# A change to a kernel

A Trainium2 kernel in raw Bass. Each change is traced through the code before it is run; then its result is given, and at the end why.

## The inputs

From the reference program:

~~~python
kernel_name = 'mk_dlrm_tower_d1_rec_r8_135d03'
~~~

The reference program's inputs, by name, type and shape:

~~~text
dense_ctx: float32 [1024, 16]
ids: int32 [1024, 50]
tbl_0: float32 [1000, 300]
tbl_1: float32 [12500, 300]
tbl_2: float32 [1000, 300]
tbl_3: float32 [1000, 300]
tbl_4: float32 [1250, 300]
tbl_5: float32 [12500, 300]
tbl_6: float32 [1250, 300]
tbl_7: float32 [1000, 300]
tbl_8: float32 [1250, 300]
tbl_9: float32 [12500, 300]
tbl_10: float32 [1000, 300]
tbl_11: float32 [12500, 300]
tbl_12: float32 [1250, 300]
tbl_13: float32 [1250, 300]
tbl_14: float32 [1250, 300]
tbl_15: float32 [1250, 300]
tbl_16: float32 [1000, 300]
tbl_17: float32 [1000, 300]
tbl_18: float32 [12500, 300]
tbl_19: float32 [1000, 300]
tbl_20: float32 [1000, 300]
tbl_21: float32 [1000, 300]
tbl_22: float32 [1250, 300]
tbl_23: float32 [1000, 300]
tbl_24: float32 [1000, 300]
tbl_25: float32 [1000, 300]
tbl_26: float32 [1250, 300]
tbl_27: float32 [1000, 300]
tbl_28: float32 [12500, 300]
tbl_29: float32 [1000, 300]
tbl_30: float32 [1000, 300]
tbl_31: float32 [1250, 300]
tbl_32: float32 [1000, 300]
tbl_33: float32 [1000, 300]
tbl_34: float32 [1000, 300]
tbl_35: float32 [1250, 300]
tbl_36: float32 [1250, 300]
tbl_37: float32 [1250, 300]
tbl_38: float32 [1000, 300]
tbl_39: float32 [1250, 300]
tbl_40: float32 [1000, 300]
tbl_41: float32 [1250, 300]
tbl_42: float32 [1250, 300]
tbl_43: float32 [1250, 300]
tbl_44: float32 [1000, 300]
tbl_45: float32 [1000, 300]
tbl_46: float32 [1250, 300]
tbl_47: float32 [1250, 300]
tbl_48: float32 [1250, 300]
tbl_49: float32 [1250, 300]
r_label_embedding: float32 [1024, 200, 300]
W_top1: float32 [216, 512]
b_top1: float32 [512]
W_top2: float32 [512, 256]
b_top2: float32 [256]
W_top3: float32 [256, 1]
L0_rec_w1: float32 [300, 8]
L0_rec_b1: float32 [8]
L0_rec_w2: float32 [8, 1]
L0_rec_w3: float32 [300, 8]
L0_rec_b3: float32 [8]
L0_rec_w4: float32 [8, 1]
L0_rec_w5: float32 [600, 300]
L0_rec_b5: float32 [300]
L0_rec_w6: float32 [300, 300]
L0_rec_b6: float32 [300]
L0_rec_w7: float32 [44850, 300]
L0_rec_b7: float32 [300]
L0_rec_w8: float32 [600, 300]
L0_rec_b8: float32 [300]
L0_rec_v: float32 [300, 4]
~~~

## The kernel

This version passes the check below. Parts that the changes do not touch are left out, as marked.

~~~python
from contextlib import ExitStack
import numpy as np
import concourse.bass as bass
from concourse import mybir
F32 = mybir.dt.float32
I32 = mybir.dt.int32
ALU = mybir.AluOpType
ACT = mybir.ActivationFunctionType
AX_X = mybir.AxisListType.X
P = 128
BATCH, FIELDS, EMB, LABELS, RANK, HIDDEN = 1024, 50, 300, 200, 4, 8
CTX, TOP1, TOP2 = 16, 512, 256
TILES = BATCH // P
PAD = float(-2 ** 32 + 1)
DISTANCES = EMB // 2
FINE = 5
COARSE = DISTANCES // FINE
THIRD = P // 3
LEFT = EMB - 2 * P - THIRD
PARTS = [(0, COARSE), (2, 1), (3, COARSE // 3), (1, COARSE)]
PART_AT = [0, 30, 31, 41]
FOLDED = (FINE + 1) // 2
ODD = COARSE * LEFT
PHASE_ROWS = [P, P, 2 * ODD, 3 * THIRD]
UNITS = sum(n for _, n in PARTS)
CHUNKS = UNITS * FINE
STAGGER = PART_AT[3]
STARTS = [UNITS * (t // 2) + STAGGER * (t % 2) for t in range(TILES)]
ENDS = [at + UNITS for at in STARTS]
TOTAL = ENDS[-1]
RING = 3
W7_RING = 4
PLACES = 3
HH = 448
FG = 5
NFG = FIELDS // FG
HALF = 2 * FG
HALVES = NFG
SLAB = 8
SLABS = LABELS // SLAB
SLOTS = 4
X_SLOTS = FIELDS // SLAB
END_SLOTS = X_SLOTS + SLOTS
OUT8 = 2
Z_RING = 3
DIAGS = 10
JUNK = 3
LAB_FIELDS = SLOTS * SLAB
QC, QCN = 120, 2 * EMB // 120
EC, ECN = 100, EMB // 100
ZW = LABELS + CTX
ZC, ZCN = ZW // 2, 2
M1, M2 = TOP1 // P, TOP2 // P
CONSTS, FOLD_CONSTS = 8, 6
CHAIN = 8
HEAD_ABS = 2 * FG
NA = 30
GROUPS = [range(NA), range(NA, FIELDS)]
BY_DVE = [range(22, NA), range(40, FIELDS)]
BY_PE = [range(22), range(NA, 40)]
DVE0 = [2 * len(fields) for fields in BY_DVE]
PE0 = [2 * len(fields) for fields in BY_PE]
CHAIN0 = 16
def active(u):
    return sorted((t for t in range(TILES) if STARTS[t] <= u < ENDS[t]), key=lambda t: t % 2)
def part_of(u):
    return sum(u % UNITS >= at for at in PART_AT) - 1
def part_count(u):
    return u // UNITS * len(PARTS) + part_of(u)
def phase_of(u):
    return PARTS[part_of(u)][0], u % UNITS - PART_AT[part_of(u)]
def rows_of(u):
    return PHASE_ROWS[phase_of(u)[0]]
def chunks_of(u):
    return FOLDED if phase_of(u)[0] == 2 else FINE
CHUNKS_IN_ROUND = sum(chunks_of(u) for u in range(UNITS))
def chunks_before(u):
    return u // UNITS * CHUNKS_IN_ROUND + sum(chunks_of(v) for v in range(u % UNITS))
def shifts_of(u):
    return FOLDED if phase_of(u)[0] == 2 else FINE
def fills_of(u):
    return (shifts_of(u) + 1) // 2
def begins_part(u):
    return u % UNITS in PART_AT
def fills_up_to(u):
    return sum(fills_of(v) for v in range(u + 1) if begins_part(v))
def slots_of(u):
    slots = [t % 2 for t in active(u)]
    return slots[0], len(slots)
def hh_at(t):
    return t % 2 * 2 + t // 2 % 2
def gathers(t):
    return 16 * FG * (t // 2 + 1)
def wsums_before(t):
    return sum(DVE0) + (t - 1) * 2 * FIELDS if t else 0
COST = {"dots": 40, "wsums": 45, "slab": 32, "mask": 15, "normalise": 8, "pooled": 9}
CROSS, UNIT, GATHER, LOAD_W7, LOAD_SLAB = (0, 8, 14), (0, 29, 57), 70, 20, 33
FIRST_CROSS, GATHERED, FIRST_GATHER, PACE = 45, -230, 63, 75
def plan():
    before, items, tail = [], [[] for _ in range(TOTAL)], []
    pool_ticks, loads = {}, [(0, "w7", u) for u in range(W7_RING)]
    dots = [("dots", t, h) for t in range(1, TILES) for h in range(HALVES)]
    rest = [item for t in range(1, TILES) for item in
            [("mask", t, 0), ("normalise", t, 0)] + [("wsums", t, h) for h in range(HALVES)] + [("pooled", t, 0)]]
    slabs = [("slab", t, s) for t in range(TILES) for s in range(SLABS)]
    now = c = abs_tick = normalise_at = 0
    mask_at = {}
    begun, ended = {}, {-1: FIRST_CROSS, -2: 0, -3: 0}
    landed, weighed, slab_end, slab_ready, switch = {}, {}, [], {}, None
    gather_end = GATHERED
    for t, j in [(1, j) for j in range(NFG)] + [(2, j) for j in range(LAB_FIELDS // FG)]:
        gather_end += FIRST_GATHER
        landed[t, j] = gather_end + 20
    def slot_free(n):
        if switch is not None and n >= switch:
            if n < switch + X_SLOTS:
                return weighed[TILES - 1, HALVES - 1]
            return slab_end[n - END_SLOTS]
        return slab_end[n - SLOTS] if n >= SLOTS else weighed.get((1, HALVES - 1), 1e9)
    while c < TOTAL or len(slab_end) < len(slabs):
        u, nslab, due, held = c - 1, len(slab_end), 1e9, False
        if c < TOTAL:
            due = FIRST_CROSS if c < 2 else begun[c - 2] + 0.45 * UNIT[len(active(c - 2))]
            held = bool(rest) and c > STARTS[rest[0][1]] - 8
            if now >= due and not held:
                now = max(now, ended[c - RING]) + CROSS[len(active(c))]
                begun[c] = max(ended[c - 1], now + 15)
                ended[c] = begun[c] + UNIT[len(active(c))]
                if c + W7_RING < TOTAL:
                    loads.append((ended[c], "w7", c + W7_RING))
                c += 1
                continue
        here = before if c == 0 else items[u] if c < TOTAL else tail
        item, at = None, 1e9
        if rest:
            item, at = rest[0], 0
            kind, t, h = item
            if (kind == "mask" and u < mask_at.get(t, 1e9) or kind == "normalise" and u < normalise_at
                    or kind == "pooled" and t > 1 and u < STARTS[t - 1] - 4):
                at = due
        if dots and dots[0][1] <= rest[0][1] + 1:
            when = landed.get(dots[0][1:], 1e9)
            if dots[0][1] == rest[0][1] or at > now and when <= now:
                item, at = dots[0], when
        slab, slab_at = None, 1e9
        if nslab < len(slabs):
            slab = slabs[nslab]
            if nslab not in slab_ready and slot_free(nslab) < 1e9:
                free = slot_free(nslab)
                loads.append((free, "slab", nslab))
                slab_ready[nslab] = max(free + 45, slab_ready.get(nslab - 1, 0) + LOAD_SLAB
                                        + LOAD_W7 * (c < TOTAL))
            slab_at = slab_ready.get(nslab, 1e9)
            if c < TOTAL and u < ENDS[slab[1]] + 4:
                slab_at = max(slab_at, due)
        wanted = max(0, (u - UNITS - 4) * PACE // 100)
        urgent = False
        if item:
            left = sum(COST[kind] for kind, t, _ in dots + rest if t == rest[0][1])
            urgent = held or left > (STARTS[rest[0][1]] - 9 - u) * (UNIT[2] - CROSS[2]) * 0.8
        if item and at <= now and (urgent or nslab >= wanted or slab_at > now):
            pass
        elif slab and slab_at <= now and (nslab < wanted + 4 or c == TOTAL):
            item = slab
        elif not (item and at <= now):
            now = min(when for when in (1e9 if held else due, at, slab_at) if when > now)
            continue
        here.append(item)
        kind, t, h = item
        now += COST[kind]
        if kind == "slab":
            slab_end.append(now)
            continue
        if kind == "dots":
            dots.pop(0)
            for n in range(h * FG, (h + 1) * FG):
                if t > 1 or n >= HEAD_ABS:
                    abs_tick = max(abs_tick + 1, (u + 1) * FINE)
                    pool_ticks.setdefault(abs_tick, []).append(("abs", t, n))
            if h == HALVES - 1:
                pool_ticks.setdefault((u + 1) * FINE + 1, []).append(("exp_scores", t, 0))
                mask_at[t] = max(u + 1, abs_tick // FINE + 1)
            continue
        rest.pop(0)
        assert u <= STARTS[t] - 8, (item, u)
        if kind == "mask":
            pool_ticks.setdefault((u + 1) * FINE, []).append(("exp_softmax", t, 0))
            normalise_at = u + 2
        if kind == "wsums":
            weighed[t, h] = now
            if t + 1 < TILES and (t + 1, h) not in landed:
                gather_end = max(gather_end, now) + GATHER
                landed[t + 1, h] = gather_end + 25
        if kind == "pooled" and t == TILES - 1:
            switch = (nslab + 2 * SLOTS - 1) // SLOTS * SLOTS
    loads.sort(key=lambda load: load[0])
    return before, items, tail, pool_ticks, [load[1:] for load in loads], switch
BEFORE, ITEMS, TAIL, POOL_TICKS, LOADS, SWITCH = plan()
LABELLED = {item[1]: u for u in range(TOTAL) for item in ITEMS[u] if item[::2] == ("slab", SLABS - 1)}
BY_POOL = [(TILES - 1) * SLABS + s for s in range(1, SLABS, 3)]
TAIL = [(kind, t, s) for kind, t, s in TAIL if t * SLABS + s not in BY_POOL]
assert all((kind, t * SLABS + s) != ("slab", n) for n in BY_POOL for u in ITEMS for kind, t, s in u)
ROWS_OF = {"dots": HALF, "slab": SLAB}
ROWS_BEFORE, _rows = {}, JUNK
for _item in [("dots", 0, h) for h in range(HALVES)] + BEFORE + [i for u in ITEMS for i in u] + TAIL:
    ROWS_BEFORE[_item] = _rows
    _rows += ROWS_OF.get(_item[0], 0)
def slab_slot(n):
    if n < SWITCH:
        return n % SLOTS, n // SLOTS + 1
    turn, slot = divmod(n - SWITCH + SLOTS, END_SLOTS)
    return slot, turn + (SWITCH // SLOTS if slot < SLOTS else 1)
def schedule():
    at = {}
    for u in range(1, TOTAL):
        if begins_part(u):
            first = u - (9 if phase_of(u)[0] == 2 else 5)
            for n in range(fills_of(u)):
                at[(first + n) * FINE + 2] = ("fill", u, n)
    for t in range(TILES):
        if t:
            at[(STARTS[t] - 7) * FINE + 2] = ("qt", t, 0)
            at[(STARTS[t] - 6) * FINE + 2] = ("h", t, 0)
        if ENDS[t] < TOTAL:
            at[ENDS[t] * FINE + 4] = ("f7t", t, 0)
            at[ENDS[t] * FINE + 8] = ("out8", t, 0)
    late = []
    tops = ("zt", "h1", "h2", "y")
    for t in range(TILES):
        tick = (LABELLED.get(t, TOTAL) + 1) * FINE + 2
        taken = sorted(at)
        while any(tick - 4 < k < tick + 19 for k in taken):
            tick += 1
        if tick + 16 > TOTAL * FINE:
            late.append(t)
            continue
        for n, name in enumerate(tops):
            at[tick + 4 * n] = (name, t, 0)
    end = [("f7t", TILES - 1, 0), ("out8", TILES - 1, 0)] + [(name, t, 0) for t in late for name in tops]
    copies = {}
    for tick, (name, of, n) in sorted(at.items()):
        if name == "f7t":
            copies.setdefault(tick - 2, []).append(("f7s", of, 0))
        if name == "fill" and phase_of(of)[0] >= 2:
            copies.setdefault(tick - 2, []).append(("dup", of, n))
        copies.setdefault(tick + (2 if name == "fill" else 3), []).append((name, of, n))
    return at, end, copies
BURSTS, END_BURSTS, COPIES = schedule()
def dlrm_tower(nc, ids, tables, labels, ctx_in, w_score, b_rep, w5, w6, b7_in, w7, w8a_in, w8b,
               v_i, v_j, top1, bias1, top2, bias2, top3, ident_in, y_out):
    with ExitStack() as ctx:
        def sb(name, shape, dt=F32):
            return ctx.enter_context(nc.sbuf_tensor(name, shape, dt))
        def ps(name, shape):
            return ctx.enter_context(nc.psum_tensor(name, shape, F32))
        def sem(name):
            return ctx.enter_context(nc.semaphore(name))
        ident = sb("ident", [P, P])
        w5_sb = sb("w5_sb", [QC + 1, QCN, EMB])
        w68 = sb("w68", [EC + 1, ECN, EMB])
        w8_sb = sb("w8_sb", [EC + 1, ECN, EMB])
        top1_sb = sb("top1_sb", [ZC, ZCN, TOP1])
        bias1_sb = sb("bias1_sb", [P, M1])
        top2_sb = sb("top2_sb", [P, M1, TOP2])
        bias2_sb = sb("bias2_sb", [P, M2])
        top3_sb = sb("top3_sb", [P, M2])
        pads = sb("pads", [P, FIELDS])
        g_all = sb("g_all", [P, CHUNKS])
        score_b = sb("score_b", [P, 2])
        ids_sb = sb("ids_sb", [P, TILES, FIELDS], I32)
        x = sb("x", [P, FIELDS, EMB])
        absum = sb("absum", [P, 2, FIELDS])
        columns = sb("columns", [P, 7, 2])
        top, ntop, exsum, rsum, top_a, exsum_a, factor = (columns[:, i, :] for i in range(7))
        score = sb("score", [P, 2, 2, FIELDS])
        empty = sb("empty", [P, FIELDS], I32)
        ex = sb("ex", [P, 2, FIELDS])
        qa = sb("qa", [P, 2, 2, EMB])
        q = sb("q", [P, 2 * EMB])
        hh = sb("hh", [P, 4, HH])
        fine = sb("fine", [P, PLACES, FINE, 2 * P])
        dup = sb("dup", [P, 2, 2, P])
        picked = sb("picked", [P, RING, 2, P])
        prod = sb("prod", [P, RING, FINE, 2 * P])
        w7_sb = sb("w7_sb", [P, W7_RING, FINE * EMB])
        out8 = sb("out8", [P, OUT8, EMB])
        big = sb("big", [P, 2 * ECN * P])
        small = sb("small", [P, EMB])
        qt = big[:, 0:QCN * P]
        f7t, ht = (big[:, n * ECN * P:(n + 1) * ECN * P] for n in range(2))
        ones = big[96:P, (QCN - 1) * P:2 * ECN * P]
        h1t = big[:, 0:M1 * P]
        f7s = small[:, 0:EMB]
        zt = small[0:ZC, 0:ZCN * P]
        h2t = small[:, 0:M2 * P]
        diag = fine[:, PLACES - 1].rearrange("p m b -> p (m b)")[:, 0:DIAGS * P].rearrange(
            "p (d b) -> p d b", d=DIAGS)
        lab = sb("lab", [P, SLOTS * SLAB, EMB])
        lab_flat = lab[:].rearrange("p k e -> p (k e)")
        at = [0]
        def early(rows, *dims):
            n = int(np.prod(dims))
            at[0] += n
            view = lab_flat[0:rows, LAB_FIELDS * EMB - at[0]:LAB_FIELDS * EMB - at[0] + n]
            return view.rearrange("p (a b) -> p a b", a=dims[0]) if len(dims) == 2 else view
        score_w = early(HIDDEN, 2, EMB + 1)
        score_v = early(HIDDEN, 2, P)
        w6t = early(EC, ECN, EMB + 1)
        w8a = early(EC, ECN, EMB)
        b7 = early(EC + 1, ECN, EC + 1)
        junk = sb("junk", [P, JUNK, EMB], mybir.dt.bfloat16)
        waste = sb("waste", [P, 2, EMB], mybir.dt.bfloat16)
        z = sb("z", [P, Z_RING, ZW])
        context = sb("context", [P, TILES, CTX])
        acc = ps("acc", [P, 3, 512])
        coarse = ps("coarse", [P, 2, 512])
        misc = ps("misc", [P, 512])
        heads = ps("heads", [P, 2, 512])
        score_consts = sem("score_consts")
        fold_consts = sem("fold_consts")
        g_consts = sem("g_consts")
        ident_loaded = sem("ident_loaded")
        consts = sem("consts")
        filled = sem("filled")
        g_ready = sem("g_ready")
        ids_loaded = sem("ids_loaded")
        first_ids = sem("first_ids")
        gathered = [[sem(f"gathered{parity}_{j}") for j in range(NFG)] for parity in range(2)]
        abs_done = sem("abs_done")
        rows_done = sem("rows_done")
        exp1_done = sem("exp1_done")
        chain = sem("chain")
        ntop_ready = sem("ntop_ready")
        exp2_done = sem("exp2_done")
        wsum_done = sem("wsum_done")
        diag_ready = sem("diag_ready")
        diag_used = sem("diag_used")
        first_sums = sem("first_sums")
        factor_ready = sem("factor_ready")
        q_ready = sem("q_ready")
        cross_ready = sem("cross_ready")
        w7_loaded = [sem(f"w7_loaded{i}") for i in range(W7_RING)]
        picked_ready = sem("picked_ready")
        half_picked = sem("half_picked")
        coarse_ready = sem("coarse_ready")
        fine_ready = sem("fine_ready")
        chunk_ready = sem("chunk_ready")
        unit_used = sem("unit_used")
        pe_step = sem("pe_step")
        copied = sem("copied")
        out8_ready = sem("out8_ready")
        slab_loaded = [sem(f"slab_loaded{i}") for i in range(END_SLOTS)]
        y_stored = sem("y_stored")
        multiplied = sem("multiplied")
        sums_done = sem("sums_done")
        copy_ready = sem("copy_ready")
        context_ready = sem("context_ready")
        v_rows = prod[:].rearrange("p r m b -> p (r m b)")[:, 0:2 * CHUNKS * RANK].rearrange(
            "p (two n) -> p two n", two=2)
        label_rows = labels.rearrange("(t p) k e -> t p (k e)", p=P)
        def row_of(t, n):
            return lab[:, n, :] if t == 1 and n < LAB_FIELDS else x[:, n, :]
        def slab_place(slot):
            if slot < SLOTS:
                return lab[:, slot * SLAB:(slot + 1) * SLAB, :]
            return x[:, (slot - SLOTS) * SLAB:(slot - SLOTS + 1) * SLAB, :]
        row8 = heads[:, :, EMB + 1:EMB + 1 + EMB // 2]
        def hh_cols(u, start, *tail):
            tiles = active(u)
            cols = hh[:, bass.ds(hh_at(tiles[0]), 1), bass.ds(start, 1)]
            step = hh_at(tiles[-1]) - hh_at(tiles[0])
            return bass.AP(tensor=cols.tensor, offset=cols.offset,
                           ap=[list(cols.ap[0]), [max(step, 1) * HH, len(tiles)]]
                           + [list(dim) for dim in tail])
        HEAD_BURSTS = [("qt", 0, 0), ("h", 0, 0)] + [("fill", 0, n) for n in range(fills_of(0))]
        steps_in_order = HEAD_BURSTS + [BURSTS[tick] for tick in sorted(BURSTS)] + END_BURSTS
        Z_TURNED = {t: 3 + steps_in_order.index(("zt", t, 0)) for t in range(TILES)}
        Q_TURNED = {t: 3 + steps_in_order.index(("qt", t, 0)) for t in range(TILES)}
        class Steps:
            def __init__(self):
                self.pe = self.copied = self.fine = self.out8 = 0
            def copy(self, name, u, n):
                if name == "fill":
                    self.fine += 1
                elif name == "out8":
                    self.out8 += 1
                elif name == "dup":
                    self.copied += (1 + (phase_of(u)[0] == 2)) * len(range(2 * n, min(2 * n + 2, shifts_of(u))))
                else:
                    self.copied += {"f7s": 1, "qt": 2, "h": 2, "f7t": 2, "zt": 1, "h1": M1, "h2": M2,
                                    "y": 1}[name]
        block = ctx.enter_context(nc.Block())
        @block.sync
        def _(sp):
            sp.dma_start(ids_sb[:, 0, :], ids[0:P, :]).then_inc(first_ids, 16)
            sp.dma_start(score_w, w_score).then_inc(score_consts, 16)
            sp.dma_start(score_v, b_rep).then_inc(score_consts, 16)
# ... lines 398 to 410 left out
            for kind, n in LOADS:
                if kind == "w7":
                    if n >= W7_RING:
                        sp.wait_ge(unit_used, n - W7_RING + 1)
                    width = chunks_of(n) * EMB
                    sp.dma_start(w7_sb[:, n % W7_RING, 0:width], w7[n % UNITS][:, 0:width]
                                 ).then_inc(w7_loaded[n % W7_RING], 16)
                    continue
                slot, _ = slab_slot(n)
                t, s = divmod(n, SLABS)
                if n < SLOTS:
                    sp.wait_ge(wsum_done, wsums_before(1) + 2 * SLAB * (n + 1))
                elif SWITCH <= n < SWITCH + X_SLOTS:
                    sp.wait_ge(wsum_done, wsums_before(TILES))
                else:
                    held = n - SLOTS if n < SWITCH else n - END_SLOTS
                    if held in BY_POOL:
                        sp.wait_ge(sums_done, SLAB * (BY_POOL.index(held) + 1))
                    else:
                        sp.wait_ge(rows_done, ROWS_BEFORE["slab", held // SLABS, held % SLABS] + SLAB)
                sp.dma_start(slab_place(slot).rearrange("p k e -> p (k e)"),
                             label_rows[t, :, s * SLAB * EMB:(s + 1) * SLAB * EMB]
                             ).then_inc(slab_loaded[slot], 16)
        @block.gpsimd
        def _(pool):
# ... lines 436 to 438 left out
            def gather(t, n):
                pool.indirect_dma_start(
                    out=row_of(t, n), out_offset=None, in_=tables[n],
                    in_offset=bass.IndirectOffsetOnAxis(ap=ids_sb[:, t, n:n + 1], axis=0)
                ).then_inc(gathered[t % 2][n // FG], 16)
# ... lines 444 to 453 left out
            for t in range(2, TILES):
                for n in range(FIELDS):
                    if t > 2 and n % FG == 0 or t == 2 and n >= LAB_FIELDS and (n == LAB_FIELDS or n % FG == 0):
                        pool.wait_ge(wsum_done, wsums_before(t - 1) + 2 * FG * (n // FG + 1))
                    gather(t, n)
# ... lines 459 to 465 left out
            for n in BY_POOL:
                slot, loads = slab_slot(n)
                pool.wait_ge(slab_loaded[slot], 16 * loads)
                pool.tensor_tensor(slab_place(slot), slab_place(slot), row8, ALU.mult).then_inc(multiplied, 1)
        @block.vector
        def _(dve):
# ... lines 472 to 477 left out
            def make_g():
                dve.wait_ge(g_consts, 32)
                dve.tensor_tensor(v_rows[:, 0, :], v_rows[:, 0, :], v_rows[:, 1, :],
                                  ALU.mult).then_inc(g_ready, 1)
                dve.wait_ge(g_ready, 1)
                dve.tensor_reduce(g_all[:], v_rows[:, 0, :].rearrange("p (n r) -> p n r", r=RANK),
                                  AX_X, ALU.add).then_inc(g_ready, 1)
            def row(count, in0, in1, out, parts=1):
                dve.wait_ge(rows_done, count - JUNK + 1)
                unused = junk[:, count % JUNK, :]
                if parts > 1:
                    unused, in0 = (v.rearrange("p (h e) -> p h e", h=parts) for v in (unused, in0))
                dve.scalar_tensor_tensor(unused, in0, 1.0, in1, ALU.mult, ALU.mult,
                                         accum_out=out).then_inc(rows_done, 1)
            def dots(t, half):
                dve.wait_ge(gathered[t % 2][half], gathers(t))
                for i in range(HALF):
                    n, head = (half * HALF + i) // 2, i % 2
                    row(ROWS_BEFORE["dots", t, half] + i, row_of(t, n), heads[:, head, 0:EMB],
                        score[:, t % 2, head, n:n + 1])
            def then(t, k):
                dve.wait_ge(chain, CHAIN0 + (t - 1) * CHAIN + k)
            def mask(t):
                dve.wait_ge(abs_done, FIELDS * (t + 1))
                dve.tensor_scalar(empty[:], absum[:, t % 2, :], 0.0, None, ALU.is_equal).then_inc(chain, 1)
                dve.wait_ge(exp1_done, 2 * (t + 2))
                then(t, 1)
                dve.memset(rsum, 0.0).then_inc(chain, 1)
                for head in range(2):
                    dve.copy_predicated(score[:, t % 2, head, :], empty[:], pads[:]).then_inc(chain, 1)
                then(t, 4)
                dve.tensor_reduce(top, score[:, t % 2], AX_X, ALU.max).then_inc(chain, 1)
                then(t, 5)
                dve.tensor_scalar(ntop, top, -1.0, None, ALU.mult).then_inc(ntop_ready, 1)
            def normalise(t):
                dve.wait_ge(exp2_done, 2 * (t + 2))
                dve.reciprocal(rsum, exsum).then_inc(chain, 1)
                then(t, 6)
                for head in range(2):
                    dve.tensor_scalar(ex[:, head, :], ex[:, head, :], rsum[:, head:head + 1], None,
                                      ALU.mult).then_inc(chain, 1)
                then(t, 8)
            def weigh(t, k, n, head, part):
                if k < 4:
                    dve.tensor_scalar(part, row_of(t, n), ex[:, head, n:n + 1], None,
                                      ALU.mult).then_inc(wsum_done, 1)
                else:
                    dve.wait_ge(wsum_done, wsums_before(t) + k - 3)
                    dve.scalar_tensor_tensor(part, row_of(t, n), ex[:, head, n:n + 1], part,
                                             ALU.mult, ALU.add).then_inc(wsum_done, 1)
            def wsums(t, half):
                for k in range(half * HALF, (half + 1) * HALF):
                    weigh(t, k, k // 2, k % 2, qa[:, k // 2 % 2, k % 2, :])
            def pooled(t):
                dve.wait_ge(wsum_done, wsums_before(t + 1))
                dve.wait_ge(pe_step, Q_TURNED[t - 1])
                dve.tensor_tensor(q[:].rearrange("p (h e) -> p h e", h=2), qa[:, 0], qa[:, 1],
                                  ALU.add).then_inc(q_ready, 1)
                dve.wait_ge(q_ready, t + 1)
            def first_top(group, top, before):
                fields = GROUPS[group]
                lo, hi = fields[0], fields[-1] + 1
                dve.wait_ge(abs_done, hi)
                dve.tensor_scalar(empty[:, lo:hi], absum[:, 0, lo:hi], 0.0, None,
                                  ALU.is_equal).then_inc(chain, 1)
                dve.wait_ge(exp1_done, 2 * (group + 1))
                dve.wait_ge(chain, before + 1)
                for head in range(2):
                    dve.copy_predicated(score[:, 0, head, lo:hi], empty[:, lo:hi],
                                        pads[:, lo:hi]).then_inc(chain, 1)
                dve.wait_ge(chain, before + 3)
                dve.tensor_reduce(top, score[:, 0, :, lo:hi], AX_X, ALU.max).then_inc(chain, 1)
                dve.wait_ge(chain, before + 4)
            def first_group():
                dve.memset(columns[:, 2:4, :], 0.0).then_inc(chain, 1)
                first_top(0, top_a, 1)
                dve.tensor_scalar(ntop, top_a, -1.0, None, ALU.mult).then_inc(ntop_ready, 1)
            def weigh_first(i):
                n, head = BY_DVE[0][i // 2], i % 2
                if i == 0:
                    dve.wait_ge(exp2_done, 2)
                part = qa[:, i // 2 % 2, head, :]
                if i < 4:
                    dve.tensor_scalar(part, x[:, n, :], ex[:, head, n:n + 1], None,
                                      ALU.mult).then_inc(wsum_done, 1)
                else:
                    dve.wait_ge(wsum_done, i - 3)
                    dve.scalar_tensor_tensor(part, x[:, n, :], ex[:, head, n:n + 1], part,
                                             ALU.mult, ALU.add).then_inc(wsum_done, 1)
            def second_group():
# ... lines 568 to 570 left out
                dve.wait_ge(exp2_done, 2)
                dve.tensor_scalar(ntop, top, -1.0, None, ALU.mult).then_inc(ntop_ready, 1)
                dve.wait_ge(wsum_done, DVE0[0])
                dve.tensor_tensor(qa[:, 0], qa[:, 0], qa[:, 1], ALU.add).then_inc(first_sums, 1)
# ... lines 575 to 582 left out
                for head in range(2):
                    dve.tensor_scalar(ex[:, head, NA:FIELDS], ex[:, head, NA:FIELDS], rsum[:, head:head + 1],
                                      None, ALU.mult).then_inc(chain, 1)
                dve.tensor_tensor(factor, factor, rsum, ALU.mult).then_inc(chain, 1)
                dve.wait_ge(chain, 16)
                dve.wait_ge(first_sums, 1)
                sums = [qa[:, 1], q[:].rearrange("p (h e) -> p h e", h=2)]
                for i in range(DVE0[1]):
                    n, head = BY_DVE[1][i // 2], i % 2
                    part = sums[i // 2 % 2][:, head, :]
                    if i < 4:
                        dve.tensor_scalar(part, x[:, n, :], ex[:, head, n:n + 1], None,
                                          ALU.mult).then_inc(wsum_done, 1)
                    else:
                        dve.wait_ge(wsum_done, DVE0[0] + i - 3)
                        dve.scalar_tensor_tensor(part, x[:, n, :], ex[:, head, n:n + 1], part,
# ... lines 599 to 612 left out
            def cross(u):
# ... lines 614 to 623 left out
                dve.tensor_tensor(prod[0:rows, u % RING, 0:chunks, slot * P:(slot + n) * P],
                                  fine[0:rows, part_count(u) % PLACES, 0:chunks, slot * P:(slot + n) * P],
                                  window, ALU.mult).then_inc(cross_ready, 1)
            def slab(t, s):
                if s == 0:
                    dve.wait_ge(out8_ready, t + 1)
                    if t == 0:
                        dve.wait_ge(consts, 16 * CONSTS)
                    if t:
                        dve.wait_ge(rows_done, ROWS_BEFORE["slab", t - 1, SLABS - 1] + SLAB)
                    if t >= Z_RING:
                        dve.wait_ge(pe_step, Z_TURNED[t - Z_RING])
# ... lines 636 to 639 left out
                    dve.wait_ge(copy_ready, t + 1)
                slot, loads = slab_slot(t * SLABS + s)
                dve.wait_ge(slab_loaded[slot], 16 * loads)
                for k in range(SLAB):
                    row(ROWS_BEFORE["slab", t, s] + k, slab_place(slot)[:, k, :], row8,
                        z[:, t % Z_RING, s * SLAB + k:s * SLAB + k + 1], 2)
            def take(items):
                for kind, t, n in items:
                    if kind == "dots":
                        dots(t, n)
# ... lines 650 to 655 left out
                    elif kind == "pooled":
                        pooled(t)
                    elif kind == "slab":
                        slab(t, n)
            for half in range(HALVES):
                dots(0, half)
# ... lines 662 to 675 left out
        def _(pe):
            steps = Steps()
            def done(ins):
                ins.then_inc(pe_step, 1)
                steps.pe += 1
            def after_copies():
                pe.wait_ge(copied, steps.copied)
                if steps.fine:
                    pe.wait_ge(fine_ready, steps.fine)
                if steps.out8:
                    pe.wait_ge(out8_ready, steps.out8)
            def turn_coarse(u):
                pe.wait_ge(picked_ready, u + 1)
                if phase_of(u)[0] == 2:
                    pe.wait_ge(half_picked, u // UNITS + 1)
                if u >= 2:
                    pe.wait_ge(cross_ready, u - 1)
                rows = rows_of(u)
                for t in active(u):
                    last = pe.transpose(coarse[0:rows, u % 2, t % 2 * P:(t % 2 + 1) * P],
                                        picked[:, u % RING, t % 2, 0:rows], ident[:])
                last.then_inc(coarse_ready, 1)
            def turn_fine(u, n):
                phase, _ = phase_of(u)
                rows = PHASE_ROWS[phase]
                for m in range(2 * n, min(2 * n + 2, shifts_of(u))):
                    for t in active(u):
                        dst = misc[0:rows, (m % 2 * 2 + t % 2) * P:(m % 2 * 2 + t % 2 + 1) * P]
                        if phase < 2:
                            start = (EMB, P)[phase] - m
                            last = pe.transpose(dst, hh[:, hh_at(t), start:start + P], ident[:])
                        else:
                            last = pe.transpose(dst, dup[:, m % 2, t % 2, 0:rows], ident[:])
                done(last)
            def scratch(t):
                return acc[:, t % 3, :]
            def turn_q(t):
                pe.wait_ge(q_ready, t + 1)
                for c in range(QCN):
                    dst = scratch(t)[0:QC, c * P:(c + 1) * P] if c < 4 else misc[0:QC, 0:P]
                    last = pe.transpose(dst, q[:, c * QC:(c + 1) * QC], ident[:])
                done(last)
            def make_h(t):
                dst = scratch(t)[:, 0:EMB]
                for c in range(QCN):
                    rows = QC + (c == QCN - 1)
                    last = pe.matmul(dst, qt[0:rows, c * P:(c + 1) * P], w5_sb[0:rows, c, :],
                                     start=c == 0, stop=c == QCN - 1)
                done(last)
            def turn_f7(t):
                for c in range(ECN):
                    pe.transpose(scratch(t)[0:EC, c * P:(c + 1) * P], f7s[:, c * EC:(c + 1) * EC], ident[:])
                for c in range(ECN):
                    last = pe.transpose(misc[0:EC, c * P:(c + 1) * P],
                                        hh[:, hh_at(t), c * EC:(c + 1) * EC], ident[:])
                done(last)
            def make_out8(t):
                dst = scratch(t)[:, 0:EMB]
                for c in range(ECN):
                    pe.matmul(dst, f7t[0:EC, c * P:(c + 1) * P], w8_sb[0:EC, c, :], start=c == 0, stop=False)
                for c in range(ECN):
                    rows = EC + (c == ECN - 1)
                    last = pe.matmul(dst, ht[0:rows, c * P:(c + 1) * P], w68[0:rows, c, :],
                                     start=False, stop=c == ECN - 1)
                done(last)
            def turn_z(t):
                pe.wait_ge(rows_done, ROWS_BEFORE["slab", t, SLABS - 1] + SLAB)
                pe.wait_ge(context_ready, t + 1)
                if t == TILES - 1:
                    pe.wait_ge(sums_done, SLAB * len(BY_POOL))
                for c in range(ZCN):
                    last = pe.transpose(misc[0:ZC, c * P:(c + 1) * P], z[:, t % Z_RING, c * ZC:(c + 1) * ZC], ident[:])
                done(last)
            def make_h1(bank):
                for m in range(M1):
                    for c in range(ZCN):
                        last = pe.matmul(acc[:, bank, m * P:(m + 1) * P], top1_sb[:, c, m * P:(m + 1) * P],
                                         zt[:, c * P:(c + 1) * P], start=c == 0, stop=c == ZCN - 1)
                done(last)
            def make_h2():
                for m in range(M2):
                    for c in range(M1):
                        last = pe.matmul(misc[:, m * P:(m + 1) * P], top2_sb[:, c, m * P:(m + 1) * P],
                                         h1t[:, c * P:(c + 1) * P], start=c == 0, stop=c == M1 - 1)
                done(last)
            def make_y():
                for c in range(M2):
                    last = pe.matmul(misc[0:1, 0:P], top3_sb[:, c:c + 1], h2t[:, c * P:(c + 1) * P],
                                     start=c == 0, stop=c == M2 - 1)
                done(last)
            def burst(name, of, n, bank):
                if name == "f7t":
                    steps.copy("f7s", of, n)
                if name == "fill" and phase_of(of)[0] >= 2:
                    steps.copy("dup", of, n)
                after_copies()
# ... lines 772 to 797 left out
            for m in range(ECN):
                cols = EC + (m == ECN - 1)
                for c in range(ECN):
                    last = pe.matmul(acc[0:cols, m, 0:EMB], w6t[:, c, m * EC:m * EC + cols], w8a[:, c, :],
                                     start=c == 0, stop=m < ECN - 1 and c == ECN - 1)
            for c in range(ECN):
                rows = EC + (c == ECN - 1)
# ... lines 805 to 808 left out
            pe.wait_ge(copied, steps.copied)
            for group, sums in enumerate((acc[:, 1:3], coarse)):
                for i in range(PE0[group]):
                    n, head = BY_PE[group][i // 2], i % 2
# ... lines 813 to 822 left out
            for u in range(TOTAL):
                rows, chunks, tiles = rows_of(u), chunks_of(u), active(u)
                pe.wait_ge(w7_loaded[u % W7_RING], 16 * (u // W7_RING + 1))
                for m in range(FINE):
                    if m < chunks:
                        pe.wait_ge(chunk_ready, chunks_before(u) + m + 1)
                        for t in tiles:
                            last = pe.matmul(acc[:, t % 3, 0:EMB],
                                             prod[0:rows, u % RING, m, t % 2 * P:(t % 2 + 1) * P],
                                             w7_sb[0:rows, u % W7_RING, m * EMB:(m + 1) * EMB],
                                             start=u == STARTS[t] and m == 0,
                                             stop=u == ENDS[t] - 1 and m == chunks - 1)
                        if m == chunks - 1:
                            last.then_inc(unit_used, 1)
                    if m == 0 and u + 2 < TOTAL:
                        turn_coarse(u + 2)
                    if u * FINE + m in BURSTS:
# ... lines 840 to 844 left out
        def _(act):
            steps = Steps()
            def turned():
                steps.pe += 1
                act.wait_ge(pe_step, steps.pe)
            def copy(out, in_, func=ACT.Copy, **kw):
                act.activation(out, in_, func, **kw).then_inc(copied, 1)
            def pick_window(u):
# ... lines 853 to 857 left out
                elif phase == 2:
                    cols = hh_cols(u, 2 * P + THIRD + 1, [FINE, COARSE], [1, LEFT])
                    half = out[:, :, ODD:2 * ODD].rearrange("p t (k n) -> p t k n", k=COARSE)
                    out = out[:, :, 0:ODD].rearrange("p t (k n) -> p t k n", k=COARSE)
                else:
                    cols = hh_cols(u, 2 * P + 3 * FINE * k + 1, [FINE, 3], [1, THIRD])
                    out = out[:, :, 0:3 * THIRD].rearrange("p t (k n) -> p t k n", k=3)
# ... lines 865 to 869 left out
            def repeat_fine(u, n):
                phase, _ = phase_of(u)
                slot, tiles = slots_of(u)
                start, width = ((2 * P + THIRD, LEFT), (2 * P, THIRD))[phase - 2]
                times = (COARSE, 3)[phase - 2]
                for m in range(2 * n, min(2 * n + 2, shifts_of(u))):
                    cols = hh_cols(u, start - m, [0, times], [1, width])
                    copy(dup[:, m % 2, slot:slot + tiles, 0:times * width].rearrange(
                        "p t (k n) -> p t k n", k=times), cols)
                    if phase == 2:
                        copy(dup[:, m % 2, slot:slot + tiles, ODD:2 * ODD].rearrange(
                            "p t (k n) -> p t k n", k=times), hh_cols(u, start - FOLDED - m, [0, times], [1, width]))
            def copy_fine(u, n):
                rows = rows_of(u)
                slot, tiles = slots_of(u)
                ms = range(2 * n, min(2 * n + 2, shifts_of(u)))
                made = misc[0:rows, 0:len(ms) * 2 * P].rearrange("p (m b) -> p m b", b=2 * P)
                act.activation(fine[0:rows, part_count(u) % PLACES, ms[0]:ms[-1] + 1,
                                    slot * P:(slot + tiles) * P],
                               made[:, :, slot * P:(slot + tiles) * P], ACT.Copy).then_inc(fine_ready, 1)
            def respond(name, of, n, bank):
# ... lines 891 to 894 left out
                elif name == "dup":
                    repeat_fine(of, n)
                else:
                    turned()
                if name == "fill":
# ... lines 900 to 910 left out
                elif name == "out8":
                    if of >= OUT8:
                        act.wait_ge(rows_done, ROWS_BEFORE["slab", of - OUT8, SLABS - 1] + SLAB)
                    act.activation(out8[:, of % OUT8, :], acc[:, of % 3, 0:EMB],
                                   ACT.Copy).then_inc(out8_ready, 1)
# ... lines 916 to 933 left out
            def sum_abs(t, n):
                act.wait_ge(gathered[t % 2][n // FG], gathers(t))
                if FIELDS * t + n >= 2:
                    act.wait_ge(abs_done, FIELDS * t + n - 1)
                act.activation(waste[:, n % 2, :], row_of(t, n), ACT.Abs,
                               accum_out=absum[:, t % 2, n:n + 1]).then_inc(abs_done, 1)
            def sum_rows(n):
                act.wait_ge(multiplied, n + 1)
                slot, _ = slab_slot(BY_POOL[n])
                for k in range(SLAB):
                    column = BY_POOL[n] % SLABS * SLAB + k
                    product = slab_place(slot)[:, k, :]
                    act.activation(product, product, ACT.Copy,
                                   accum_out=z[:, (TILES - 1) % Z_RING, column:column + 1]).then_inc(sums_done, 1)
            def exp_scores(t, fields=range(FIELDS)):
                act.wait_ge(rows_done, ROWS_BEFORE["dots", t, fields[-1] // FG] + HALF)
                for head in range(2):
                    scores = score[:, t % 2, head, fields[0]:fields[-1] + 1]
                    act.activation(scores, scores, ACT.Exp,
                                   bias=score_b[:, head:head + 1]).then_inc(exp1_done, 1)
            def exp_softmax(t):
                act.wait_ge(ntop_ready, t + 2)
                for head in range(2):
                    act.activation(ex[:, head, :], score[:, t % 2, head, :], ACT.Exp,
                                   bias=ntop[:, head:head + 1],
                                   accum_out=exsum[:, head:head + 1]).then_inc(exp2_done, 1)
            def exp_first(group):
# ... lines 961 to 967 left out
                for head in range(2):
                    act.activation(ex[:, head, lo:hi], score[:, 0, head, lo:hi], ACT.Exp,
                                   bias=ntop[:, head:head + 1],
                                   accum_out=(exsum if group else exsum_a)[:, head:head + 1]
                                   ).then_inc(exp2_done, 1)
            def make_diags(group, some):
                for i in some:
                    n, head = BY_PE[group][i // 2], i % 2
                    k = sum(PE0[:group]) + i
                    if k >= DIAGS:
                        act.wait_ge(diag_used, k - DIAGS + 1)
                    act.activation(diag[:, k % DIAGS, :], ident[:], ACT.Copy,
                                   scale=ex[:, head, n:n + 1]).then_inc(diag_ready, 1)
# ... lines 981 to 983 left out
            def abs_group(j):
                for n in range(j * FG, (j + 1) * FG):
                    sum_abs(0, n)
# ... lines 987 to 1000 left out
            late = range(NA // FG, NFG)
            for i, j in enumerate(late):
                make_diags(0, range(PE0[0] * i // (len(late) + 1), PE0[0] * (i + 1) // (len(late) + 1)))
                abs_group(j)
# ... lines 1005 to 1023 left out
            for u in range(TOTAL):
# ... lines 1025 to 1027 left out
                for m in range(FINE):
                    if m < chunks_of(u):
                        chunk = prod[0:rows, u % RING, m, slot * P:(slot + n) * P]
                        pair = u % UNITS * FINE + m
                        act.activation(chunk, chunk, ACT.Copy,
                                       scale=g_all[0:rows, pair:pair + 1]).then_inc(chunk_ready, 1)
                    if m == 1 and u + RING < TOTAL:
                        pick_window(u + RING)
                    tick = u * FINE + m
# ... lines 1037 to 1046 left out
            for name, of, n in END_BURSTS:
                if name == "zt":
                    for summed in range(*((2, len(BY_POOL)) if of == TILES - 1 else (0, 2))):
                        sum_rows(summed)
                respond(name, of, n, TILES % 3)
# ... lines 1052 to 1065 left out
_OUT = ((BATCH, 1), "float32")
def kernel(**inputs):
    import concourse.bacc as _bacc
    from concourse.bass_utils import run_bass_kernel_spmd as _run
    a = {k: np.asarray(v) for k, v in inputs.items()}
    lo, hi, once = pair_order()
    row_of = lo * EMB - lo * (lo + 1) // 2 - lo - 1 + hi
    w7 = np.zeros((UNITS, FINE, P, EMB), np.float32)
    w7[once] = a["L0_rec_w7"][row_of[once]]
    w7 = w7.transpose(0, 2, 1, 3)
    def pair_rows(idx):
        out = np.zeros((UNITS, FINE, P, RANK), np.float32)
        out[once] = a["L0_rec_v"][idx[once]]
        return out.transpose(2, 0, 1, 3).reshape(P, -1)
    def split(w, rows):
        return w.reshape(-1, rows, w.shape[-1]).transpose(1, 0, 2)
    def columns(b, rows):
        return b.reshape(-1, rows).T
    def with_row(w, b):
        out = np.zeros((w.shape[0] + 1, *w.shape[1:]), np.float32)
        out[:-1], out[-1, -1] = w, b
        return out
    b7 = np.zeros((EC + 1, ECN, EC + 1), np.float32)
    b7[:EC, :, EC] = columns(a["L0_rec_b7"], EC)
    b7[EC, ECN - 1, EC] = 1.0
    w_score = np.stack([np.concatenate([a["L0_rec_w1"], a["L0_rec_b1"][None]]).T,
                        np.concatenate([a["L0_rec_w3"], a["L0_rec_b3"][None]]).T], 1)
    v_score = np.stack([np.repeat(a["L0_rec_w2"], P, 1), np.repeat(a["L0_rec_w4"], P, 1)], 1)
    arrays = {
# ... lines 1095 to 1098 left out
        "w5": with_row(split(a["L0_rec_w5"], QC), a["L0_rec_b5"]),
        "w6t": split(np.concatenate([a["L0_rec_w6"].T, a["L0_rec_b6"][:, None]], 1), EC), "b7": b7,
        "w7": w7.reshape(UNITS, P, -1),
        "w8a": split(a["L0_rec_w8"][:EMB], EC),
        "w8b": with_row(split(a["L0_rec_w8"][EMB:], EC), a["L0_rec_b8"]),
# ... lines 1104 to 1111 left out
    for name, array in arrays.items():
        array = np.ascontiguousarray(array)
        sent[f"in_{name}"] = array
        aps[name] = nc.dram_tensor(f"in_{name}", array.shape, mybir.dt.from_np(array.dtype),
                                   kind="ExternalInput").ap()
    shape, dtype = _OUT
    y = nc.dram_tensor("out_y", shape, mybir.dt.from_np(np.dtype(dtype)), kind="ExternalOutput").ap()
    g = aps
    dlrm_tower(nc, g["ids"], [g[f"tbl_{n}"] for n in range(FIELDS)], g["labels"], g["ctx"],
               g["w_score"], g["v_score"], g["w5"], g["w6t"], g["b7"], g["w7"],
               g["w8a"], g["w8b"], g["v_i"], g["v_j"], g["top1"], g["bias1"],
               g["top2"], g["bias2"], g["top3"], g["ident"], y)
    return _run(nc, [sent], core_ids=[0]).results[0]["out_y"]
~~~

## The check

Each version is built for the chip and then run in the instruction-level simulator with its race detector on. The run must end, and the outputs must be finite and agree with the reference within bounds. A version can fail by a data race, a semaphore race, a deadlock, NaN or inf, wrong values, a read of memory that it has not written, or a refusal by the build. The simulator fills memory that was never written with NaN and refuses most reads of bytes that still belong to an earlier tile. The race detector takes semaphore waits and drains, with what follows from them, as order. Queue order serves between TensorE's matmuls and transposes, except in the row-tile case below; on another engine it does not order a compute instruction's write after an earlier compute instruction's read, whatever the distance. It also counts as data races, when nothing orders them, two engines on one PSUM bank and 32-partition quadrant, reads included; two matmuls from different row tiles of one tiling mode into one bank and quadrant; and two Pool instructions in which different Q7 cores both read or both write the same 16 partitions, the cores being counted from each operand's start partition. A wait on an engine's compute instruction covers its earlier compute instructions. Most reads of SBUF or PSUM bytes last written under another tensor's name are refused, padding included.

## Change 1, to the kernel above

~~~diff
--- before.py
+++ after.py
@@ -95,6 +95,7 @@
     return sum(DVE0) + (t - 1) * 2 * FIELDS if t else 0
 COST = {"dots": 40, "wsums": 45, "slab": 32, "mask": 15, "normalise": 8, "pooled": 9}
 CROSS, UNIT, GATHER, LOAD_W7, LOAD_SLAB = (0, 8, 14), (0, 29, 57), 70, 20, 33
+FIRST_SLABS = 58
 FIRST_CROSS, GATHERED, FIRST_GATHER, PACE = 45, -230, 63, 75
 def plan():
     before, items, tail = [], [[] for _ in range(TOTAL)], []
@@ -147,7 +148,8 @@
             slab = slabs[nslab]
             if nslab not in slab_ready and slot_free(nslab) < 1e9:
                 free = slot_free(nslab)
-                loads.append((free, "slab", nslab))
+                apart = UNIT[2] * (nslab - switch) if switch is not None and nslab < switch + X_SLOTS else 0
+                loads.append((free + apart, "slab", nslab))
                 slab_ready[nslab] = max(free + 45, slab_ready.get(nslab - 1, 0) + LOAD_SLAB
                                         + LOAD_W7 * (c < TOTAL))
             slab_at = slab_ready.get(nslab, 1e9)
@@ -193,8 +195,12 @@
                 landed[t + 1, h] = gather_end + 25
         if kind == "pooled" and t == TILES - 1:
             switch = (nslab + 2 * SLOTS - 1) // SLOTS * SLOTS
-    loads.sort(key=lambda load: load[0])
-    return before, items, tail, pool_ticks, [load[1:] for load in loads], switch
+    loads = [load[1:] for load in sorted(loads, key=lambda load: load[0])]
+    early = [("slab", n) for n in range(SLOTS)]
+    loads = [load for load in loads if load not in early]
+    for n in range(SLOTS):
+        loads.insert(loads.index(("w7", FIRST_SLABS + 2 * n)), early[n])
+    return before, items, tail, pool_ticks, loads, switch
 BEFORE, ITEMS, TAIL, POOL_TICKS, LOADS, SWITCH = plan()
 LABELLED = {item[1]: u for u in range(TOTAL) for item in ITEMS[u] if item[::2] == ("slab", SLABS - 1)}
 BY_POOL = [(TILES - 1) * SLABS + s for s in range(1, SLABS, 3)]
~~~

### Trace

1. Hunks.
- `FIRST_SLABS = 58`: a new constant.
- `apart`: shifts the sort time of slab loads once `switch` is set. It touches the order of the SP queue, not `slab_ready`.
- The end of `plan`: slabs 0 to 3 are removed and re-inserted before `("w7", 58 + 2 * n)`. This touches the `lab` slots, `slab_loaded` and `w7_loaded`.

2. Does the DVE or Pool plan move? `slab_ready[nslab] = max(free + 45, ...)` uses `free`, not `free + apart`. `items`, `pool_ticks` and `switch` therefore come out as before, and so do `ROWS_BEFORE`, `BY_POOL` and `slab_slot`. Only the order of `LOADS` changes.

3. Are the inserts well formed? UNITS = 30+1+10+30 = 71, and STARTS = 0, 41, 71, 112, 142, 183, 213, 254. TOTAL is 325. w7 entries exist for 0 to 324, so `index` finds 58, 60, 62 and 64. Each slab tuple occurs once, because the `slab_ready` guard prevents a second append, so each slot keeps its load count.

4. Can slab 0 block SP before w7 58? It waits on `wsum_done >= wsums_before(1) + 16`. The plan asserts `u <= STARTS[t] - 8`, so the tile 1 sums lie in items up to u = 33. w7 57 was issued after `unit_used >= 54`. PE can reach unit 54 only after crosses beyond 33, so the sums are done. Slab 3 (before w7 64) waits for 64 more sums, which are also done.

5. Do slabs 0 to 3 come too late? `slab(0, 0)` waits for `out8_ready >= 1`, from the burst at tick 71*5+8 = 363, in unit 72. The DVE thus cannot use slab 0 before cross 72. SP issues slab 3 after w7 63, which needs `unit_used >= 60`. Nothing in units up to 60 needs a slab, so no cycle forms. Slab 4 is sorted by `slab_end[0]`, after those w7 entries, so the order within a slot holds.

6. Are the overwritten bytes free? Slab n < 4 covers `lab` fields 8n to 8n+7, and its wait still covers `2 * SLAB * (n + 1)` weighted sums. The ACT Abs reads of those rows precede `mask(1)` through `abs_done`, and the sums follow it. Delay removes no order.

7. x slots, nslab = switch to switch+5: `apart` is 0, 57, 114, 171, 228, 285. The wait stays `wsums_before(TILES)`. `switch` is at least nslab+4 at the moment of pooling. Before slab switch+5 the DVE has at least nine slabs of 32 plus the crosses between them, more than 285 time units. The w7 loads ahead of it in SP order belong to units reached before that, so no cycle forms.

8. What of nslab < switch? The condition has no lower bound, so `57 * (nslab - switch)` is negative. At pooling, `switch = (nslab + 7) // 4 * 4`, and nslab itself already has its load. Slab nslab+1 gets -171, -342, -285 or -228 for nslab mod 4 = 0, 1, 2, 3. Later slabs get 57 less each.

9. Can such an early entry block SP for ever? Slab n waits for `rows_done` of slab n-4, in items of some unit u. Cross u needs the coarse turn made in PE unit u-2, after its `w7_loaded` wait. The w7 load u-2 is sorted at `ended[u-6]`. With the plan's figures a slab often ends near `ended[u-2] + 15`.
- Shift 171: SP place near `ended[u-5] + 15`, after w7 u-2. It closes.
- Shift 228: near `ended[u-6] + 15`, still after, by a small margin.
- Shift 285 or 342: before w7 u-2, which closes a cycle SP -> DVE slab -> cross -> PE -> w7 load.

10. Which residue holds? It depends on nslab at `pooled(7)`, a result of a greedy run of several hundred steps with `wanted`, `urgent` and `held`. The bounds are u between 209 and 246 and nslab somewhat above 100. The residue cannot be formed by hand. Units stretched by DVE overload move `ended[u-6]` further back and widen the margin.

11. Slab order: an entry with shift a precedes the load of slab n-4 only if four slabs took less than a. The nominal pace of 0.75 per unit gives 304, so 171, 228 and 285 are clear and 342 is not. With a normal order, each SP wait on a slot counts a finished use, and `slab_loaded` has one load in flight per slot, as the Trainium skill's "DMA: Bandwidth & Descriptors" asks.

12. Weighing. Data and semaphore orders are untouched, since every load keeps its own wait. The only fault possible is a deadlock from the negative `apart` under two of the four residues. The riskiest new access is the early slot of slab nslab+1. Its wait `ROWS_BEFORE[...] + SLAB` keeps the bytes safe, and the place of w7 u-2 decides progress. The forecast leans narrowly to a pass, with deadlock as the alternative.

Verdict before the run: it passes the check (chance of passing: 56 in 100).

### Result

The version deadlocked.

~~~text
DeadlockException: Deadlock detected!
simulate(): machine quiescent with 17 timeline(s) still parked — deadlock:
  Core 0: PE waits for SP, SP waits for DVE, DVE waits for PE.
  Core 0: PE is stuck at I-15081 (EventSemaphore, just before kernel.py:836): w7_loaded2 (Sem144) is 912 and must be >= 928. SP I-743 (DMACopy, kerne
~~~

## Trying a fix

Steps 8 and 9 found this fault: 928 is 16 * 58, so PE lacks `w7_loaded` for unit 230, inside step 10's range. SP likely holds that load behind a slab below `switch`, moved forward by negative `apart`. The message is cut in SP's line. The shift needs a lower bound.

~~~diff
--- before.py
+++ after.py
@@ -149,5 +149,6 @@
             if nslab not in slab_ready and slot_free(nslab) < 1e9:
                 free = slot_free(nslab)
-                apart = UNIT[2] * (nslab - switch) if switch is not None and nslab < switch + X_SLOTS else 0
+                apart = (UNIT[2] * (nslab - switch)
+                         if switch is not None and switch <= nslab < switch + X_SLOTS else 0)
                 loads.append((free + apart, "slab", nslab))
                 slab_ready[nslab] = max(free + 45, slab_ready.get(nslab - 1, 0) + LOAD_SLAB
~~~

Slabs below `switch`, slabs 0 to 3 apart, return to the sort time of their freed slot, as in the passing kernel, and the six x slots keep their spacing of 0 to 285. Each of those six waits only for the weighted sums of the last tile, so a later place cannot hold w7 loads back. The remaining risk is slab `switch + 5`, placed only just before the DVE needs it or before a lab load that waits for it; nine slabs of 32 already exceed 285. Chance of passing: 90 in 100.

The patched version passed the check.

The run confirms that the deadlock goes when slabs below `switch` get no shift; the patched version was not run on a chip. It does not show which of step 9's shifts occurred. The patch cures the order in which SP takes its loads and adds no wait. It gives up only the unintended forward moves: `FIRST_SLABS` and the spacing of the six x loads stay.

## Why change 1 failed

The deciding rule comes from the code: SP takes `LOADS` in order, and a blocked wait holds all later ones. A chip would hang too, since the waits cannot be met. The Trainium skill's "Debugging Trainium Hangs" lists an unsatisfiable set of waits as a cause. Before the change, each slab load from slab 4 up to `switch` sorted at its own `free`, the planned end of the slab whose place it reuses, so the w7 loads that this slab depended on came ahead of it.

The trace in hindsight. Steps 8 and 9 found the negative shift and the very cycle. Step 10 then stopped: "The residue cannot be formed by hand". Step 12 turned that gap into a narrow pass, although step 9 had two of four residues closing the cycle and a third clear only "by a small margin". That margin rested on "often ends near `ended[u-2] + 15`", which was never taken from a run of `plan`. All of `plan` and its constants are printed. Running it from its start through the last `pooled` item and on gives `nslab`, `switch` and each sort key to set against the key `ended[n - W7_RING]` of each w7 load from `W7_RING` on. Which residue occurred is not shown by the message.

Step 4 has a slip: slab 3 waits for `wsums_before(1) + 64`, which is 48 sums beyond slab 0's wait, not "64 more". Its conclusion is unaffected, and the patched version keeps the insertions at `FIRST_SLABS`.

To carry over. When a change adds an offset to the sort key of loads on one in-order queue, check its sign over every index the condition admits. A load sorted before the event that its own wait needs can block the loads that event depends on.
